# A change to a kernel

A Trainium2 kernel in Tile. Each change is traced through the code before it is run; then its result is given, and at the end why.

## The inputs

From the reference program:

~~~python
kernel_name = 'mk_conv_seq_d2_conv_nhwc64_547b87'
~~~

The reference program's inputs, by name, type and shape:

~~~text
x: float32 [8, 32, 32, 64]
L0_conv_W_curv: float32 [64, 64]
L0_conv_b_curv: float32 [64]
L0_conv_fn_gamma: float32 [64]
L0_conv_fn_beta: float32 [64]
L0_conv_W_det: float32 [64, 64]
L0_conv_b_det: float32 [64]
L0_conv_dw1: float32 [3, 3, 1, 64]
L0_conv_dw2: float32 [3, 3, 1, 64]
L0_conv_bn_gamma: float32 [64]
L0_conv_bn_beta: float32 [64]
L0_conv_W_coeff: float32 [128, 4]
L0_conv_b_coeff: float32 [4]
L0_conv_generators: float32 [4, 64, 64]
L0_conv_W_geo: float32 [384, 64]
L0_conv_b_geo: float32 [64]
L0_conv_W_hol: float32 [3, 64]
L0_conv_b_hol: float32 [64]
L0_conv_W_gate: float32 [64, 64]
L0_conv_b_gate: float32 [64]
L0_conv_layer_scale: float32 [64]
L1_conv_W_curv: float32 [64, 64]
L1_conv_b_curv: float32 [64]
L1_conv_fn_gamma: float32 [64]
L1_conv_fn_beta: float32 [64]
L1_conv_W_det: float32 [64, 64]
L1_conv_b_det: float32 [64]
L1_conv_dw1: float32 [3, 3, 1, 64]
L1_conv_dw2: float32 [3, 3, 1, 64]
L1_conv_bn_gamma: float32 [64]
L1_conv_bn_beta: float32 [64]
L1_conv_W_coeff: float32 [128, 4]
L1_conv_b_coeff: float32 [4]
L1_conv_generators: float32 [4, 64, 64]
L1_conv_W_geo: float32 [384, 64]
L1_conv_b_geo: float32 [64]
L1_conv_W_hol: float32 [3, 64]
L1_conv_b_hol: float32 [64]
L1_conv_W_gate: float32 [64, 64]
L1_conv_b_gate: float32 [64]
L1_conv_layer_scale: float32 [64]
~~~

## The kernel

This version passes the check below. Lines that stand in the diff are not repeated here, as marked.

~~~python
from contextlib import ExitStack
import concourse.bass as bass
import concourse.tile as tile
from concourse import mybir
from concourse._compat import with_exitstack
F32 = mybir.dt.float32
AF = mybir.ActivationFunctionType
ALU = mybir.AluOpType
# ... lines 9 to 15 stand in the diff
EPS = 1e-6
P = 128
NW = 341
O1, O2, O3, O4 = 1, 5, 21, 85
VW = NW + 16
# ... lines 21 to 238 stand in the diff
                t[:, O3:O4].rearrange("p (a b c) -> p a b c", a=4, b=4),
                q[:, O3:O4].rearrange("p (c b a) -> p a b c", a=4, b=4),
                -1.0,
            )
# ... lines 243 to 324 stand in the diff
            b1.unsqueeze(2).to_broadcast([P, 8, 4, 4]),
            ALU.mult,
        )
        v2 = v[:, 0:8, O2:O3]
        tt(v2, a2, b2, ALU.add)
        tt(v2, v2, t2.rearrange("p j a b -> p j (a b)"), ALU.add)
        v3 = v[:, 0:8, O3:O4]
        tt(
            v3.rearrange("p j (a b) -> p j a b", a=4),
            a1.unsqueeze(3).to_broadcast([P, 8, 4, 16]),
# ... lines 335 to 341 stand in the diff
            b1.unsqueeze(2).to_broadcast([P, 8, 16, 4]),
            ALU.mult,
        )
        tt(v3, v3, t3.rearrange("p (j c) -> p j c", j=8), ALU.add)
        tt(
            v[:, 0:8, O4:NW].rearrange("p j (a b) -> p j a b", a=16),
            a2.unsqueeze(3).to_broadcast([P, 8, 16, 16]),
# ... lines 349 to 370 stand in the diff
        if mi == 0:
            nc.vector.scalar_tensor_tensor(
# ... lines 373 to 498 stand in the diff
    half = np.kron(np.eye(2), np.ones((64, 64)))
    c[:, C_CEN : C_CEN + 128] = np.eye(128) - half / 64
    for q in range(4):
        for h in range(2):
            for g in range(4):
                c[32 * q + 4 * h + g, C_SEL + g * 128 + h * 64 : C_SEL + g * 128 + (h + 1) * 64] = 1.0
    for h in range(2):
        c[h * 64 : (h + 1) * 64, C_MV + h] = 1.0 / 64
        c[h * 64 : (h + 1) * 64, C_MC + h] = 0.01 / 64
        for j in range(32):
            c[h * 64 + h * 32 + j, C_IDH + j] = 1.0
    return c
def _layer(np, inputs, li):
    w = {k[len(f"L{li}_conv_") :]: np.asarray(v) for k, v in inputs.items() if k.startswith(f"L{li}_conv_")}
    geo = w["W_geo"].reshape(6, 64, 64)
    mats = [w["W_curv"], w["W_det"]] + [np.roll(w["W_det"], s, axis=1) for s in SHIFTS] + [w["W_gate"]]
    mats += list(geo) + [np.roll(geo[2 * i + 1], s, axis=0) for i, s in enumerate(SHIFTS)]
    mats += list(w["generators"]) + [g.T for g in w["generators"]]
    mats += [w["W_coeff"][:64], w["W_coeff"][64:]]
    pack = np.concatenate(mats, axis=1)
    vecs = [w["b_curv"], w["fn_gamma"], w["fn_beta"], w["b_det"]] + [np.roll(w["b_det"], s) for s in SHIFTS]
    vecs += [w[n] for n in ("bn_gamma", "bn_beta", "b_geo", "b_hol", "b_gate", "layer_scale")] + [w["W_hol"][0]]
    vec = np.concatenate(
        [np.stack(vecs, axis=1), w["dw1"].reshape(9, 64).T, w["dw2"].reshape(9, 64).T], axis=1
    )
    bco = np.zeros((P, 1), np.float32)
    for q in range(4):
        for h in range(2):
            bco[32 * q + 4 * h : 32 * q + 4 * h + 4, 0] = w["b_coeff"]
    return {"pack": pack, "vec": vec, "whol": w["W_hol"].reshape(192), "bco": bco}
def kernel(**inputs):
    import numpy as _np
    import concourse.bacc as _bacc
    import concourse.tile as _tile
    from concourse import mybir as _mybir
    from concourse.bass_utils import run_bass_kernel_spmd as _run
    nc = _bacc.Bacc("TRN2", target_bir_lowering=False, num_devices=1)
    arrays = {}
    def given(name, a):
        a = _np.ascontiguousarray(a)
        arrays[name] = a
        return nc.dram_tensor(name, a.shape, _mybir.dt.from_np(a.dtype), kind="ExternalInput").ap()
    x = given("in_x", _np.asarray(inputs["x"]).reshape(B * S, D))
    consts = given("in_const", _constants(_np))
    layers = [_layer(_np, inputs, li) for li in range(2)]
    args = [[given(f"in_{n}{li}", w[n]) for li, w in enumerate(layers)] for n in ("pack", "vec", "whol", "bco")]
    out = nc.dram_tensor("out_0", (B * S, D), _mybir.dt.float32, kind="ExternalOutput").ap()
    with _tile.TileContext(nc) as tc:
        conv_seq_kernel(tc, x, consts, *args, out)
    r = _run(nc, [arrays], core_ids=[0])
    return _np.asarray(r.results[0]["out_0"]).reshape(B, HH, WW, D)
~~~

## The check

Each version is built for the chip and then run in the instruction-level simulator with its race detector on. The run must end, and the outputs must be finite and agree with the reference within bounds. A version can fail by a data race, a semaphore race, a deadlock, NaN or inf, wrong values, a read of memory that it has not written, or a refusal by the build. The simulator fills memory that was never written with NaN and refuses most reads of bytes that still belong to an earlier tile. Tile gives a tile its slot at its first write; tiles of one tag take their slots in the order in which the code first writes them, while other ready work may be reordered; a deadlock over slots is found when the kernel is built.

## Change 1, to the kernel above

~~~diff
--- before.py
+++ after.py
@@ -9,7 +9,6 @@
 B, HH, WW, D = 8, 32, 32, 64
 S = HH * WW
 NB = B // 2
-NCH = 8
 CH = 512
 G = 4
 SHIFTS = (1, 2, 4)
@@ -21,218 +20,234 @@
 MT = ((0, 128), (128, 128), (256, 85))
 M_GEO, M_GEOR, M_GN, M_GT, M_END = 6, 12, 15, 19, 23
 NRAW = M_END * 64 + 8
-B_CURV, B_DET, B_R, B_GATE, B_GEO, B_G, B_END = 0, 1, 2, 5, 6, 9, 13
+B_CURV, B_DET, B_R, B_GATE, B_GEO, B_G, B_END = 0, 1, 2, 5, 6, 10, 14
 (V_BCURV, V_GAMMA, V_BETA, V_BDET, V_BR, V_BNG, V_BNB, V_BGEO, V_BHOL, V_BGATE, V_LS, V_WH0) = (
     0, 1, 2, 3, 4, 7, 8, 9, 10, 11, 12, 13)
 V_DW1, V_DW2, V_END = 14, 23, 32
 C_ID, C_CEN, C_SEL, C_MV, C_MC, C_IDH, C_END = 0, 128, 256, 768, 770, 772, 804
+K_MV, K_MC, K_IDH, K_END = 256, 258, 260, 292
 @with_exitstack
 def conv_seq_kernel(ctx: ExitStack, tc: tile.TileContext, x, consts, packs, vecs, whols, bcoefs, out):
     nc = tc.nc
     keep = ctx.enter_context(tc.tile_pool(name="keep", bufs=1))
     lay = ctx.enter_context(tc.tile_pool(name="lay", bufs=2))
-    big = ctx.enter_context(tc.tile_pool(name="big", bufs=2))
     work = ctx.enter_context(tc.tile_pool(name="work", bufs=2))
+    dram = ctx.enter_context(tc.tile_pool(name="dram", bufs=2, space=bass.MemoryType.DRAM))
     ps = ctx.enter_context(tc.tile_pool(name="ps", bufs=5, space=bass.MemoryType.PSUM))
     acc = ctx.enter_context(tc.tile_pool(name="acc", bufs=3, space=bass.MemoryType.PSUM))
     counter = [0]
     def name(s):
         counter[0] += 1
         return f"{s}_{counter[0]}"
-    def bank():
-        return ps.tile([P, CH], F32, tag="ps", name=name("ps"))
-    def small(n=CH):
-        return work.tile([P, n], F32, tag="small", name=name("small"), bufs=6)
-    def wide():
-        return work.tile([P, G, CH], F32, tag="wide", name=name("wide"))
-    cst = keep.tile([P, C_END], F32, tag="cst", name="cst")
-    nc.sync.dma_start(cst, consts)
+    def bank(s="ps"):
+        return ps.tile([P, CH], F32, tag="ps", name=name(s))
+    def small(s):
+        return work.tile([P, CH], F32, tag="small", name=name(s), bufs=12)
+    def wide(s):
+        return work.tile([P, G, CH], F32, tag="wide", name=name(s), bufs=4)
+    cst = keep.tile([P, K_END], F32, tag="cst", name="cst")
+    nc.sync.dma_start(cst[:, 0:256], consts[:, 0:256])
+    nc.scalar.dma_start(cst[:, 256:K_END], consts[:, C_MV:C_END])
     ident = cst[:, C_ID : C_ID + 128]
     center = cst[:, C_CEN : C_CEN + 128]
     eps_t = keep.tile([P, 1], F32, tag="eps", name="eps_t")
     nc.vector.memset(eps_t, EPS)
-    X = keep.tile([P, NCH * CH], F32, tag="X", name="X")
-    XN = keep.tile([P, NB, HH + 2, WW + 2], F32, tag="XN", name="XN")
-    Y1 = keep.tile([P, NB, HH + 2, WW + 2], F32, tag="Y1", name="Y1")
-    GEO = keep.tile([P, NCH * CH], F32, tag="GEO", name="GEO")
-    C8 = keep.tile([P, S], F32, tag="C8", name="C8")
-    for t in (XN, Y1):
-        nc.gpsimd.memset(t[:, :, 0, :], 0.0)
-        nc.gpsimd.memset(t[:, :, HH + 1, :], 0.0)
-        nc.gpsimd.memset(t[:, :, 1 : HH + 1, 0], 0.0)
-        nc.gpsimd.memset(t[:, :, 1 : HH + 1, WW + 1], 0.0)
-    def cols(k):
-        return slice(k * CH, (k + 1) * CH)
-    def rows(t, k):
-        r = 1 + (k % 2) * 16
-        return t[:, k // 2, r : r + 16, 1 : WW + 1]
-    def rows128(t, k, n):
-        r = 1 + (k % 2) * 16 + 4 * n
-        return t[:, k // 2, r : r + 4, 1 : WW + 1]
+    mv = keep.tile([P, 2, 32], F32, tag="mv", name="mv")
+    nc.vector.memset(mv, 0.0)
+    sel = keep.tile([P, 4, 128], F32, tag="sel", name="sel")
+    nc.vector.memset(sel, 0.0)
+    for i in range(4):
+        nc.scalar.dma_start(sel[32 * i : 32 * i + 32, i, :], consts[32 * i : 32 * i + 32, C_SEL : C_SEL + 128])
+    for i in range(2):
+        nc.vector.tensor_copy(mv[:, i, 0:8:4], cst[:, K_MV + 2 * i : K_MV + 2 * i + 2])
+    X = keep.tile([P, NB * S], F32, tag="X", name="X")
+    XNs = [keep.tile([P, HH + 2, WW + 2], F32, tag=f"XN{i}", name=f"XN{i}") for i in range(2)]
+    Y1s = [keep.tile([P, HH + 2, WW + 2], F32, tag=f"Y{i}", name=f"Y{i}") for i in range(2)]
+    for t in XNs + Y1s:
+        nc.gpsimd.memset(t[:, 0, :], 0.0)
+        nc.gpsimd.memset(t[:, HH + 1, :], 0.0)
+        nc.gpsimd.memset(t[:, 1 : HH + 1, 0], 0.0)
+        nc.gpsimd.memset(t[:, 1 : HH + 1, WW + 1], 0.0)
+    def cols(q, c):
+        return X[:, q * S + c * CH : q * S + (c + 1) * CH]
+    def rows(t, c):
+        return t[:, 1 + c * 16 : 17 + c * 16, 1 : WW + 1]
     def img(ap):
         return ap.rearrange("p (r w) -> p r w", w=WW)
-    xr = x.rearrange("(h c p n) d -> c p h n d", h=2, c=NCH, p=P)
-    outr = out.rearrange("(h c p n) d -> c p h (n d)", h=2, c=NCH, p=P)
-    def load_chunk(k):
-        xin = work.tile([P, 4, 2, 64], F32, tag="small", name=name("xin"), bufs=6)
-        for h in range(2):
-            nc.sync.dma_start(xin[:, :, h, :], xr[k, :, h])
+    xr = x.rearrange("(h c p n) d -> c p h n d", h=2, c=2 * NB, p=P)
+    outr = out.rearrange("(h c p n) d -> c p h (n d)", h=2, c=2 * NB, p=P)
+    def load_chunk(q, c):
+        xin = work.tile([P, 4, 2, 64], F32, tag="small", name=name("xin"), bufs=12)
+        for h in range(2):
+            (nc.sync, nc.scalar)[h].dma_start(xin[:, :, h, :], xr[2 * q + c, :, h])
         pt = bank()
         for n in range(4):
             nc.tensor.transpose(pt[:, n * 128 : (n + 1) * 128], xin[:, n].rearrange("p h d -> p (h d)"), ident)
         nc.vector.tensor_copy(
-            X[:, cols(k)].rearrange("p (t n) -> p n t", n=4), pt.rearrange("p (n t) -> p n t", n=4)
+            cols(q, c).rearrange("p (t n) -> p n t", n=4), pt.rearrange("p (n t) -> p n t", n=4)
         )
-    def store_chunk(k):
+    def store_chunk(q, c):
         pt = bank()
-        xv = X[:, cols(k)].rearrange("p (t n) -> p n t", n=4)
+        xv = cols(q, c).rearrange("p (t n) -> p n t", n=4)
         for n in range(4):
             nc.tensor.transpose(pt[:, n * 128 : (n + 1) * 128], xv[:, n, :], ident)
-        yo = work.tile([P, 2, 256], F32, tag="small", name=name("yo"), bufs=6)
-        pv = pt.rearrange("p (n h d) -> p h n d", n=4, h=2)
-        yv = yo.rearrange("p h (n d) -> p h n d", n=4)
-        nc.scalar.copy(yv[:, 0], pv[:, 0])
-        nc.vector.tensor_copy(yv[:, 1], pv[:, 1])
-        nc.sync.dma_start(outr[k], yo)
+        yo = work.tile([P, 2, 256], F32, tag="small", name=name("yo"), bufs=12)
+        nc.scalar.copy(yo.rearrange("p h (n d) -> p h n d", n=4), pt.rearrange("p (n h d) -> p h n d", n=4, h=2))
+        nc.sync.dma_start(outr[2 * q + c], yo)
     class Layer:
         pass
     def prepare(li):
         L = Layer()
-        raw = work.tile([P, NRAW], F32, tag="cbc", name=f"raw{li}")
+        rawt = wide(f"raw{li}")
+        raw = rawt.rearrange("p g n -> p (g n)")[:, 0:NRAW]
         vec = lay.tile([P, V_END], F32, tag="vec", name=f"vec{li}")
+        rolled = small(f"rolled{li}")[:, 0:384].rearrange("p (s t d) -> p s t d", s=3, t=2)
         for h in range(2):
             nc.sync.dma_start(raw[h * 64 : (h + 1) * 64, :], packs[li])
             nc.scalar.dma_start(vec[h * 64 : (h + 1) * 64, :], vecs[li])
+            for i, s in enumerate(SHIFTS):
+                g = packs[li][:, (M_GEO + 2 * i) * 64 : (M_GEO + 2 * i + 2) * 64].rearrange("p (t d) -> p t d", t=2)
+                nc.scalar.dma_start(rolled[h * 64 : h * 64 + 64 - s, i], g[s:64])
+                nc.scalar.dma_start(rolled[h * 64 + 64 - s : (h + 1) * 64, i], g[0:s])
         wh = lay.tile([P, 192], F32, tag="wh", name=f"wh{li}")
         nc.scalar.dma_start(wh, whols[li].partition_broadcast(P))
-        bco = lay.tile([P, 1], F32, tag="bco", name=f"bco{li}")
-        nc.scalar.dma_start(bco, bcoefs[li])
+        bco = lay.tile([8, 1], F32, tag="bco", name=f"bco{li}")
+        nc.scalar.dma_start(bco, bcoefs[li][0:8])
         m = raw[:, 0 : M_END * 64].rearrange("p (m d) -> p m d", d=64)
-        bd = lay.tile([P, B_END, 128], F32, tag="bd", name=f"bd{li}")
-        nc.gpsimd.memset(bd, 0.0)
+        bd = lay.tile([P, B_END, 64], F32, tag="bd", name=f"bd{li}")
+        tt = nc.vector.tensor_tensor
+        nc.scalar.copy(bd[:, B_CURV : B_DET + 1], m[:, 0:2])
+        nc.scalar.copy(bd[:, B_GATE], m[:, 5])
+        tt(bd[:, B_R : B_R + 3], m[:, 2:5], m[:, 1:2].to_broadcast([P, 3, 64]), ALU.add)
         geo = m[:, M_GEO : M_GEO + 6].rearrange("p (s t) d -> p t s d", t=2)
-        gdiff = work.tile([P, 3, 64], F32, tag="small", name=name("gdiff"), bufs=6)
-        nc.vector.tensor_sub(gdiff, geo[:, 1], m[:, M_GEOR : M_GEOR + 3])
-        ga = work.tile([P, G, 64], F32, tag="small", name=name("ga"), bufs=6)
-        nc.vector.tensor_sub(ga, m[:, M_GT : M_GT + G], m[:, M_GN : M_GN + G])
-        co = lay.tile([P, 2, 8], F32, tag="co", name=f"co{li}")
-        nc.vector.memset(co, 0.0)
-        for h in range(2):
-            r, c = slice(h * 64, (h + 1) * 64), slice(h * 64, (h + 1) * 64)
-            nc.scalar.copy(bd[r, 0:B_GEO, c], m[r, 0:6])
-            nc.vector.tensor_add(bd[r, B_GEO : B_GEO + 3, c], geo[r, 0], gdiff[r])
-            nc.vector.tensor_scalar_mul(bd[r, B_G : B_G + G, c], ga[r], 0.1)
-            nc.scalar.copy(co[r, 0, 4 * h : 4 * h + 4], raw[r, M_END * 64 : M_END * 64 + 4])
-            nc.vector.tensor_scalar_mul(
-                co[r, 1, 4 * h : 4 * h + 4], raw[r, M_END * 64 + 4 : M_END * 64 + 8], 0.1
-            )
+        kk = small("kk")[:, 0:192].rearrange("p (s d) -> p s d", s=3)
+        kr = small("kr")[:, 0:192].rearrange("p (s d) -> p s d", s=3)
+        tt(kk, geo[:, 1], m[:, M_GEOR : M_GEOR + 3], ALU.subtract)
+        tt(kk, kk, geo[:, 0], ALU.add)
+        tt(kr, rolled[:, :, 1], geo[:, 1], ALU.subtract)
+        tt(kr, kr, rolled[:, :, 0], ALU.add)
+        nc.vector.tensor_scalar_mul(bd[:, B_GEO : B_GEO + 3], kk, 0.5)
+        tt(kr, kr, kk, ALU.add)
+        tt(kr[:, 0], kr[:, 0], kr[:, 1], ALU.add)
+        tt(kr[:, 0], kr[:, 0], kr[:, 2], ALU.add)
+        nc.vector.tensor_scalar_mul(bd[:, B_GEO + 3], kr[:, 0], -0.5)
+        ga = small("ga")[:, 0:256].rearrange("p (g d) -> p g d", g=G)
+        tt(ga, m[:, M_GT : M_GT + G], m[:, M_GN : M_GN + G], ALU.subtract)
+        nc.vector.tensor_scalar_mul(bd[:, B_G : B_G + G], ga, 0.1)
         gw = lay.tile([P, G, 64], F32, tag="gw", name=f"gw{li}")
         nc.vector.tensor_scalar_mul(gw, ga, -0.1)
+        co = lay.tile([P, 3, 8], F32, tag="co", name=f"co{li}")
+        nc.vector.memset(co, 0.0)
+        for h in range(2):
+            r = slice(h * 64, (h + 1) * 64)
+            for f in range(2):
+                o = 4 * (h ^ f)
+                nc.scalar.copy(co[r, f, o : o + 4], raw[r, M_END * 64 : M_END * 64 + 4])
+            nc.vector.tensor_scalar_mul(
+                co[r, 2, 4 * h : 4 * h + 4], raw[r, M_END * 64 + 4 : M_END * 64 + 8], 0.1
+            )
+        br = lay.tile([P, 3], F32, tag="br", name=f"br{li}")
+        tt(br, vec[:, V_BR : V_BR + 3], vec[:, V_BDET : V_BDET + 1].to_broadcast([P, 3]), ALU.add)
         dw2 = lay.tile([P, 9], F32, tag="dw2", name=f"dw2_{li}")
         nc.vector.tensor_scalar_mul(dw2, vec[:, V_DW2 : V_DW2 + 9], vec[:, V_BNG : V_BNG + 1])
         hbc = lay.tile([P, 1], F32, tag="hbc", name=f"hbc{li}")
-        nc.vector.tensor_add(hbc, vec[:, V_BHOL : V_BHOL + 1], vec[:, V_BGEO : V_BGEO + 1])
-        nc.vector.tensor_add(hbc, hbc, vec[:, V_WH0 : V_WH0 + 1])
+        tt(hbc, vec[:, V_BHOL : V_BHOL + 1], vec[:, V_BGEO : V_BGEO + 1], ALU.add)
+        tt(hbc, hbc, vec[:, V_WH0 : V_WH0 + 1], ALU.add)
         nc.vector.tensor_scalar_mul(wh, wh, 1.0 / (S * D))
-        L.vec, L.wh, L.bco, L.bd, L.co, L.gw, L.dw2, L.hbc = vec, wh, bco, bd, co, gw, dw2, hbc
+        wh4 = lay.tile([P, 64], F32, tag="wh4", name=f"wh4_{li}")
+        nc.vector.tensor_scalar_mul(wh4, wh[:, 64:128], 0.5)
+        L.vec, L.wh, L.wh4, L.bco, L.bd, L.co, L.gw, L.dw2, L.hbc, L.br = vec, wh, wh4, bco, bd, co, gw, dw2, hbc, br
         return L
     def v1(L, i):
         return L.vec[:, i : i + 1]
-    def w(L, i):
-        return L.bd[:, i, :]
-    def stats_chunk(L, k, st):
-        pc = bank()
-        nc.tensor.matmul(pc, w(L, B_CURV), X[:, cols(k)], start=True, stop=True)
-        nc.scalar.activation(rows(Y1, k), img(pc), AF.Tanh, bias=v1(L, V_BCURV))
-        px = bank()
-        nc.tensor.matmul(px, center, X[:, cols(k)], start=True, stop=True)
-        nc.vector.tensor_copy(rows(XN, k), img(px))
-        sq = small()
-        nc.scalar.activation(sq, px, AF.Square)
-        t2 = small()
-        nc.gpsimd.tensor_mul(img(t2), rows(Y1, k), rows(Y1, k))
-        for n in range(4):
-            c = (4 * k + n) * 2
-            nc.tensor.matmul(
-                st[:, c : c + 2], sq[:, n * 128 : (n + 1) * 128], cst[:, C_MV : C_MV + 2], start=True, stop=True
-            )
-            nc.tensor.matmul(
-                st[:, 64 + c : 66 + c], t2[:, n * 128 : (n + 1) * 128], cst[:, C_MC : C_MC + 2], start=True, stop=True
-            )
-    def rden_all(st):
-        sq = work.tile([P, 128], F32, tag="rd", name=name("rd"))
-        nc.scalar.activation(sq, st[:, 0:128], AF.Sqrt, bias=eps_t)
-        r = work.tile([P, 64], F32, tag="rr", name=name("rr"))
-        nc.vector.scalar_tensor_tensor(r, sq[:, 64:128], 1.0, sq[:, 0:64], ALU.add, ALU.mult)
-        nc.vector.reciprocal(r, r)
-        return r
+    def halves(specs):
+        first = True
+        for h in range(2):
+            for o, wt, mov, flip, start, stop in specs:
+                r = slice(h * 64, (h + 1) * 64)
+                t = (h ^ flip) * 64
+                ins = nc.tensor.matmul(o[t : t + 64], wt[r], mov[r], start=start, stop=stop)
+                if not first:
+                    tc.keep_in_program_order(ins)
+                first = False
     def words(L):
         gw, bd = L.gw, L.bd
-        w2 = work.tile([64, 16, 64], F32, tag="w2", name=name("w2"), bufs=1)
+        w2 = wide("w2").rearrange("p g n -> p (g n)")[:, 0:1024].rearrange("p (w d) -> p w d", d=64)
         for a0 in (0, 2):
             p2 = bank()
             for a in (a0, a0 + 1):
-                nc.tensor.matmul(
-                    p2[0:64, (a - a0) * 256 : (a - a0 + 1) * 256],
-                    bd[0:64, B_G + a, 0:64],
-                    gw[0:64].rearrange("p g d -> p (g d)"),
-                    start=True,
-                    stop=True,
-                )
-            nc.vector.tensor_copy(
-                w2[:, a0 * 4 : a0 * 4 + 8, :].rearrange("p w d -> p (w d)"), p2[0:64, :]
-            )
-        T8 = work.tile([P, 3, NW], F32, tag="T8", name=name("T8"), bufs=1)
+                halves([(p2[:, (a - a0) * 256 : (a - a0 + 1) * 256], bd[:, B_G + a], gw.rearrange("p g d -> p (g d)"),
+                         0, True, True)])
+            nc.vector.tensor_copy(w2[:, a0 * 4 : a0 * 4 + 8, :].rearrange("p w d -> p (w d)"), p2)
+            yield
         pq = [acc.tile([P, CH], F32, tag="acc", name=name("pq")) for _ in MT]
-        def evacuate(i, dst, src):
-            if i % 2:
+        evacuated = [0]
+        def evacuate(dst, src):
+            evacuated[0] += 1
+            if evacuated[0] % 2:
                 nc.scalar.copy(dst, src)
             else:
                 nc.vector.tensor_copy(dst, src)
-        for h2 in range(2):
-            W = big.tile([P, 16, NW], F32, tag="big", name=name("W"))
+        for quarter in range(4):
+            W = work.tile([P, 8, NW], F32, tag="v", name=name("W"))
             def js(jh):
-                j0 = jh * 32 + h2 * 16
-                return slice(j0, j0 + 16)
-            nc.gpsimd.tensor_copy(W[:, :, 0], cst[:, C_IDH + h2 * 16 : C_IDH + h2 * 16 + 16])
+                j0 = jh * 32 + quarter * 8
+                return slice(j0, j0 + 8)
+            nc.gpsimd.tensor_copy(W[:, :, 0], cst[:, K_IDH + quarter * 8 : K_IDH + quarter * 8 + 8])
             for jh in range(2):
                 r = slice(jh * 64, (jh + 1) * 64)
                 nc.gpsimd.tensor_copy(W[r, :, O1:O2], gw[r, :, js(jh)].rearrange("p g j -> p j g"))
             def product(dst, lefts, right):
                 n = right.shape[1]
-                pw = bank()
-                for jh in range(2):
-                    for i, left in enumerate(lefts):
-                        nc.tensor.matmul(
-                            pw[jh * 64 : (jh + 1) * 64, i * n * 16 : (i + 1) * n * 16],
-                            left,
-                            right[:, :, js(jh)],
-                            start=True,
-                            stop=True,
-                        )
-                nw = n * len(lefts)
-                evacuate(dst // 32, W[:, :, dst : dst + nw], pw[:, 0 : nw * 16].rearrange("p (w j) -> p j w", j=16))
-            letters = [bd[0:64, B_G + a, 0:64] for a in range(G)]
-            product(O2, letters, gw[0:64])
-            for a in (0, 2):
-                product(O3 + 16 * a, letters[a : a + 2], w2)
-            for ab in range(0, 16, 2):
-                lefts = [w2[:, (i % 4) * 4 + i // 4, :] for i in (ab, ab + 1)]
+                half = len(lefts) // 2
+                pws = [bank(), bank()]
+                for i in range(half):
+                    for rt in range(2):
+                        left = lefts[rt * half + i]
+                        r = slice(rt * 64, (rt + 1) * 64)
+                        for jh in range(2):
+                            nc.tensor.matmul(
+                                pws[rt][jh * 64 : (jh + 1) * 64, i * n * 8 : (i + 1) * n * 8],
+                                left[r],
+                                right[r, :, js(jh)],
+                                start=True,
+                                stop=True,
+                            )
+                nw = n * half
+                for rt in range(2):
+                    evacuate(
+                        W[:, :, dst + rt * nw : dst + (rt + 1) * nw],
+                        pws[rt][:, 0 : nw * 8].rearrange("p (w j) -> p j w", j=8),
+                    )
+            letters = [bd[:, B_G + a] for a in range(G)]
+            product(O2, letters, gw)
+            product(O3, letters, w2)
+            yield
+            for ab in range(0, 16, 8):
+                lefts = [w2[:, (i % 4) * 4 + i // 4, :] for i in range(ab, ab + 8)]
                 product(O4 + 16 * ab, lefts, w2)
+                yield
             for mi, (m0, mn) in enumerate(MT):
-                for j in range(16):
+                for j in range(8):
                     nc.tensor.matmul(
-                        pq[mi][0:mn, 0:NW],
+                        pq[mi][0:mn, m0:NW],
                         W[:, j, m0 : m0 + mn],
-                        W[:, j, :],
-                        start=(h2 == 0 and j == 0),
-                        stop=(h2 == 1 and j == 15),
+                        W[:, j, m0:NW],
+                        start=(quarter == 0 and j == 0),
+                        stop=(quarter == 3 and j == 7),
                     )
+            yield
+        for mi, mj in ((0, 1), (0, 2), (1, 2)):
+            (m0, mn), (n0, nn) = MT[mi], MT[mj]
+            t = small("mirror")
+            evacuate(t[0:mn, 0:nn], pq[mi][0:mn, n0 : n0 + nn])
+            nc.tensor.transpose(pq[mj][0:nn, m0 : m0 + mn], t[0:mn, 0:nn], ident[0:mn, 0:mn])
+        T8 = lay.tile([P, 3, NW], F32, tag="T8", name=name("T8"))
         for mi, (m0, mn) in enumerate(MT):
             q, t = pq[mi][0:mn], T8[0:mn, mi]
-            nc.scalar.copy(t[:, 0:1], q[:, 0:1])
+            nc.vector.tensor_copy(t[:, 0:1], q[:, 0:1])
             nc.vector.tensor_scalar_mul(t[:, O1:O2], q[:, O1:O2], -1.0)
-            nc.scalar.copy(
+            nc.vector.tensor_copy(
                 t[:, O2:O3].rearrange("p (a b) -> p a b", a=4), q[:, O2:O3].rearrange("p (b a) -> p a b", a=4)
             )
             nc.vector.tensor_scalar_mul(
@@ -243,82 +258,170 @@
             tv = t[:, O4:NW].rearrange("p (a b c d) -> p a b c d", a=4, b=4, c=4)
             qv = q[:, O4:NW].rearrange("p (d c b a) -> p a b c d", a=4, b=4, c=4)
             for a in range(4):
-                evacuate(a, tv[:, a], qv[:, a])
-        return T8
-    def mid_chunk(L, k, rden):
-        pr = bank()
-        for n in range(4):
-            c = (4 * k + n) * 2
+                nc.scalar.copy(tv[:, a], qv[:, a])
+        L.T8 = T8
+        yield
+    class Unit:
+        pass
+    def normalise(U):
+        L, q, XN = U.L, U.q, U.XN
+        st = bank("st")
+        U.cv = []
+        for c in range(2):
+            xk = cols(q, c)
+            pc = bank()
+            halves([(pc, L.bd[:, B_CURV], xk, 0, True, True)])
+            cv = small("cv")
+            nc.scalar.activation(cv, pc, AF.Tanh, bias=v1(L, V_BCURV))
+            U.cv.append(cv)
+            px = bank()
+            nc.tensor.matmul(px, center, xk, start=True, stop=True)
+            sq = small("sq")
+            nc.scalar.activation(sq, px, AF.Square)
+            nc.scalar.copy(rows(XN, c), img(px))
+            t2 = small("t2")
+            nc.gpsimd.tensor_mul(t2, cv, cv)
+            for i in range(4):
+                n = slice(i * 128, (i + 1) * 128)
+                nc.tensor.matmul(
+                    st[32 * i : 32 * i + 32, c * 128 : (c + 1) * 128], mv[:, 0], sq[:, n], start=True, stop=True
+                )
+            for i in range(4):
+                n = slice(i * 128, (i + 1) * 128)
+                nc.tensor.matmul(
+                    st[32 * i : 32 * i + 32, 256 + c * 128 : 256 + (c + 1) * 128], mv[:, 1], t2[:, n],
+                    start=True, stop=True,
+                )
+            yield
+        dev = small("dev")
+        nc.scalar.activation(dev, st, AF.Sqrt, bias=eps_t)
+        rden = work.tile([P, 256], F32, tag="rden", name=name("rden"), bufs=2)
+        nc.vector.scalar_tensor_tensor(rden, dev[:, 256:512], 1.0, dev[:, 0:256], ALU.add, ALU.mult)
+        nc.vector.reciprocal(rden, rden)
+        for c in range(2):
+            pr = bank()
+            for i in range(4):
+                nc.tensor.matmul(
+                    pr[:, i * 128 : (i + 1) * 128], sel[:, i], rden[:, c * 128 : (c + 1) * 128], start=True, stop=True
+                )
+            xn = rows(XN, c)
+            nc.vector.tensor_mul(xn, xn, img(pr))
+            nc.scalar.activation(xn, xn, AF.Identity, bias=v1(L, V_BETA), scale=v1(L, V_GAMMA))
+        yield
+    def features(U):
+        L, q, XN = U.L, U.q, U.XN
+        C8 = work.tile([8, S + 8], F32, tag="C8", name=name("C8"), bufs=1)
+        xn = [rows(XN, c) for c in range(2)]
+        pd = [bank(), bank()]
+        halves([(pd[c], L.bd[:, B_DET], xn[c], c, True, True) for c in range(2)])
+        sq = []
+        for c in range(2):
+            det = small("det")
+            nc.scalar.activation(det, pd[c], AF.Identity, bias=v1(L, V_BDET))
+            sq.append(wide("sq"))
+            nc.scalar.activation(sq[c][:, 3], pd[c], AF.Square, bias=v1(L, V_BDET))
+            p8 = bank()
+            o8 = p8[0:8, :]
+            nc.tensor.matmul(o8, L.co[:, c], det, start=True, stop=False)
+            nc.tensor.matmul(o8, L.co[:, 2], U.cv[c], start=False, stop=True)
+            nc.scalar.activation(C8[:, c * CH : (c + 1) * CH], o8, AF.Tanh, bias=L.bco)
+        yield
+        nc.vector.tensor_copy(C8[:, S : S + 8], C8[:, 0:8])
+        cd = dram.tile([2, G, S], F32, tag="cd", name=name("cd"), bufs=4)
+        nc.sync.dma_start(cd.rearrange("h g s -> (h g) s"), C8[:, 0:S])
+        U.cb = []
+        for c, f in ((0, 0), (1, 1), (1, 0)):
+            cb = work.tile([P, G, CH], F32, tag="cb", name=name("cb"), bufs=4)
             for h in range(2):
-                nc.tensor.matmul(
-                    pr[h * 64 : (h + 1) * 64, n * 128 : (n + 1) * 128],
-                    rden[:, c + h : c + h + 1].to_broadcast([P, 64]),
-                    ident,
-                    start=True,
-                    stop=True,
+                nc.sync.dma_start(
+                    cb[h * 64 : (h + 1) * 64], cd[h ^ f, :, c * CH : (c + 1) * CH].partition_broadcast(64)
                 )
-        xn = rows(XN, k)
-        nc.vector.tensor_mul(xn, xn, img(pr))
-        nc.vector.tensor_scalar(xn, xn, v1(L, V_GAMMA), v1(L, V_BETA), ALU.mult, ALU.add)
-        pd = bank()
-        nc.tensor.matmul(pd, w(L, B_DET), xn, start=True, stop=True)
-        det = small()
-        nc.scalar.activation(det, pd, AF.Identity, bias=v1(L, V_BDET))
-        q = k // 2
-        p8 = bank()
-        o8 = p8[32 * q : 32 * q + 8, :]
-        nc.tensor.matmul(o8, L.co[:, 0, :], det, start=True, stop=False)
-        nc.tensor.matmul(o8, L.co[:, 1, :], rows(Y1, k), start=False, stop=True)
-        nc.scalar.activation(
-            C8[32 * q : 32 * q + 8, (k % 2) * CH : (k % 2 + 1) * CH],
-            o8,
-            AF.Tanh,
-            bias=L.bco[32 * q : 32 * q + 8],
-        )
-        pp = wide()
+            U.cb.append(cb)
+        pt = bank()
+        for j in range(11):
+            nc.tensor.transpose(pt[:, j * 8 : j * 8 + 8], C8[:, j : j + 1017 : 8], ident[0:8, 0:8])
+        ct = work.tile([P, 11, 8], F32, tag="ct", name=name("ct"), bufs=2)
+        nc.vector.tensor_copy(ct.rearrange("p j c -> p (j c)"), pt[:, 0:88])
+        u1 = work.tile([P, 10, 8], F32, tag="u1", name=name("u1"), bufs=2)
+        nc.vector.tensor_add(u1, ct[:, 0:10], ct[:, 1:11])
+        U.ct, U.u1 = ct, u1
+        yield
         for i in range(3):
-            pr = bank()
-            nc.tensor.matmul(pr, w(L, B_R + i), xn, start=True, stop=True)
-            nc.vector.scalar_tensor_tensor(pp[:, i], pr, v1(L, V_BR + i), det, ALU.add, ALU.mult)
-        pg = bank()
-        for i in range(3):
-            nc.tensor.matmul(pg, w(L, B_GEO + i), pp[:, i], start=(i == 0), stop=(i == 2))
-        nc.scalar.copy(GEO[:, cols(k)], pg)
-    def bring_coefficients():
-        ct = work.tile([P, 16, B, G], F32, tag="ct", name=name("ct"), bufs=1)
-        for q in range(NB):
-            pt = bank()
-            cv = C8[32 * q : 32 * q + 8, :].rearrange("p (t j) -> p j t", j=8)
-            for j in range(8):
-                nc.tensor.transpose(
-                    pt[:, j * 8 : j * 8 + 8], cv[:, j, :], ident[32 * q : 32 * q + 8, 32 * q : 32 * q + 8]
-                )
-            nc.vector.tensor_copy(
-                ct[:, 0:8].rearrange("p j (h q) g -> p q j h g", h=2)[:, q],
-                pt[:, 0:64].rearrange("p (j h g) -> p j h g", j=8, h=2),
+            pr = [bank(), bank()]
+            halves([(pr[c], L.bd[:, B_R + i], xn[c], c, True, True) for c in range(2)])
+            for c in range(2):
+                nc.scalar.activation(sq[c][:, i], pr[c], AF.Square, bias=L.br[:, i : i + 1])
+            yield
+        pg = [bank(), bank()]
+        for i in range(4):
+            halves([(pg[c], L.bd[:, B_GEO + i], sq[c][:, i], c, i == 0, i == 3) for c in range(2)])
+        GEO = work.tile([P, 2, CH], F32, tag="GEO", name=name("GEO"), bufs=2)
+        for c in range(2):
+            nc.scalar.copy(GEO[:, c], pg[c])
+        U.GEO = GEO
+        yield
+    def convolve(U):
+        L, XN, Y1 = U.L, U.XN, U.Y1
+        def tap(t, i):
+            return t[:, i // 3 : i // 3 + HH, i % 3 : i % 3 + WW]
+        xi, yi = XN[:, 1 : HH + 1, 1 : WW + 1], Y1[:, 1 : HH + 1, 1 : WW + 1]
+        nc.vector.tensor_scalar_mul(yi, tap(XN, 0), v1(L, V_DW1))
+        yield
+        for i in range(1, 9):
+            nc.vector.scalar_tensor_tensor(yi, tap(XN, i), v1(L, V_DW1 + i), yi, ALU.mult, ALU.add)
+            yield
+        nc.scalar.activation(xi, xi, AF.Identity, bias=v1(L, V_BNB), scale=-1.0)
+        for i in range(9):
+            nc.vector.scalar_tensor_tensor(xi, tap(Y1, i), L.dw2[:, i : i + 1], xi, ALU.mult, ALU.add)
+            yield
+    def exchanged(src, s):
+        t = small(s)
+        d = t if len(src.shape) == 2 else img(t)
+        for h in range(2):
+            nc.sync.dma_start(d[h * 64 : (h + 1) * 64], src[(1 - h) * 64 : (2 - h) * 64])
+        return t
+    def spread(cb, xk):
+        u = wide("u")
+        if len(xk.shape) == 2:
+            nc.vector.tensor_mul(u, cb, xk.unsqueeze(1).to_broadcast([P, G, CH]))
+        else:
+            nc.vector.tensor_mul(
+                u.rearrange("p g (r w) -> p g r w", w=WW),
+                cb.rearrange("p g (r w) -> p g r w", w=WW),
+                xk.unsqueeze(1).to_broadcast([P, G, CH // WW, WW]),
             )
-        nc.sync.dma_start(ct[0 : P - 1, 8:16], ct[1:P, 0:8])
-        nc.sync.dma_start(ct[P - 1 : P, 8:16], ct[0:1, 0:8])
-        u1 = work.tile([P, 10, B, G], F32, tag="u1", name=name("u1"), bufs=1)
-        nc.vector.tensor_add(u1, ct[:, 0:10], ct[:, 1:11])
-        return ct, u1
-    def word_coefficients(b, ct, u1):
+        return u
+    def apply(L, us, flips, more=()):
+        pa = [bank(), bank()]
+        for g in range(G):
+            halves([(pa[c], L.bd[:, B_G + g], us[c][:, g], flips[c], g == 0, g == G - 1 and not more)
+                    for c in range(2)])
+        for i, pair in enumerate(more):
+            halves([(pa[c], ident_on_halves, pair[c][0], pair[c][1], False, i == len(more) - 1) for c in range(2)])
+        return pa
+    idh = keep.tile([P, 64], F32, tag="idh", name="idh")
+    for h in range(2):
+        r = slice(h * 64, (h + 1) * 64)
+        nc.vector.tensor_copy(idh[r], ident[r, r])
+    ident_on_halves = idh
+    def word_coefficients(U, b):
+        ct, u1 = U.ct, U.u1
+        bs = slice(4 * b, 4 * b + 4)
         tt = nc.vector.tensor_tensor
         u2 = work.tile([P, 10, 4, 4], F32, tag="u2", name=name("u2"))
         tt(
             u2,
-            ct[:, 0:10, b, :].unsqueeze(3).to_broadcast([P, 10, 4, 4]),
-            ct[:, 1:11, b, :].unsqueeze(2).to_broadcast([P, 10, 4, 4]),
+            ct[:, 0:10, bs].unsqueeze(3).to_broadcast([P, 10, 4, 4]),
+            ct[:, 1:11, bs].unsqueeze(2).to_broadcast([P, 10, 4, 4]),
             ALU.mult,
         )
         u2f = u2.rearrange("p j a b -> p j (a b)")
-        v = big.tile([P, 12, VW], F32, tag="big", name=name("v"))
+        v = work.tile([P, 8, NW], F32, tag="v", name=name("v"))
         nc.gpsimd.memset(v[:, 0:8, 0:1], 1.0)
-        a1, b1 = u1[:, 0:8, b, :], u1[:, 2:10, b, :]
+        a1, b1 = u1[:, 0:8, bs], u1[:, 2:10, bs]
         a2, b2 = u2f[:, 0:8], u2f[:, 2:10]
         tt(v[:, 0:8, O1:O2], a1, b1, ALU.add)
-        tmp = small()
-        t2 = tmp[:, 0:128].rearrange("p (j a b) -> p j a b", j=8, a=4)
+        t2 = small("t2v")[:, 0:128].rearrange("p (j a b) -> p j a b", j=8, a=4)
         tt(
             t2,
             a1.unsqueeze(3).to_broadcast([P, 8, 4, 4]),
@@ -335,7 +438,7 @@
             b2.unsqueeze(2).to_broadcast([P, 8, 4, 16]),
             ALU.mult,
         )
-        t3 = small()
+        t3 = small("t3v")
         tt(
             t3.rearrange("p (j a b) -> p j a b", j=8, b=4),
             a2.unsqueeze(3).to_broadcast([P, 8, 16, 4]),
@@ -349,22 +452,20 @@
             b2.unsqueeze(2).to_broadcast([P, 8, 16, 16]),
             ALU.mult,
         )
-        nc.scalar.copy(v[:, 0:8, NW:VW], a2)
-        nc.sync.dma_start(v[0 : P - 1, 8:12, :], v[1:P, 0:4, :])
-        nc.scalar.dma_start(v[P - 1 : P, 8:12, :], v[0:1, 0:4, :])
-        return v
-    def correlate(v, mi):
+        pv = work.tile([P, 4, VW], F32, tag="pv", name=name("pv"))
+        for a, z, a_from in ((0, 112, 1), (112, P - 1, 113), (P - 1, P, 0)):
+            nc.sync.dma_start(pv[a:z, :, 0:NW], v[a_from : a_from + z - a, 0:4])
+        tt(pv[:, :, NW:VW], a2[:, 0:4], a2[:, 4:8], ALU.add)
+        tt(pv[:, :, 0:NW], pv[:, :, 0:NW], v[:, 0:4], ALU.add)
+        return v, pv
+    def correlate(U, b, v, pv, mi):
         m0, mn = MT[mi]
         n = VW if mi == 0 else NW
         pc = acc.tile([P, CH], F32, tag="acc", name=name("pc"))
-        for j in range(8):
-            nc.tensor.matmul(
-                pc[0:mn, 0:n], v[:, j, m0 : m0 + mn], v[:, j + 4, 0:n], start=(j == 0), stop=(j == 7)
-            )
-        return pc
-    def contract(b, mi, pc, T8, R, R2):
-        mn = MT[mi][1]
-        dump = small()
+        for j in range(4):
+            nc.tensor.matmul(pc[0:mn, 0:n], v[:, 4 + j, m0 : m0 + mn], pv[:, j, 0:n], start=(j == 0), stop=(j == 3))
+        T8, R, R2, RC = U.L.T8, U.R, U.R2, U.RC
+        dump = small("dump")
         nc.vector.scalar_tensor_tensor(
             dump[0:mn, 0:NW], pc[0:mn, 0:NW], 1.0, T8[0:mn, mi], ALU.mult, ALU.mult, accum_out=R[0:mn, mi, b : b + 1]
         )
@@ -373,126 +474,111 @@
                 dump[0:1, NW:VW], pc[0:1, NW:VW], 1.0, T8[0:1, 0, O2:O3], ALU.mult, ALU.mult,
                 accum_out=R2[0:1, b : b + 1],
             )
-    def conv_steps(L):
-        steps = []
-        def tap(t, bb, i):
-            return t[:, bb, i // 3 : i // 3 + HH, i % 3 : i % 3 + WW]
-        def inner(t, bb):
-            return t[:, bb, 1 : HH + 1, 1 : WW + 1]
-        def first(bb):
-            nc.vector.tensor_scalar_mul(inner(Y1, bb), tap(XN, bb, 0), v1(L, V_DW1))
-        def one(bb, i):
-            nc.vector.scalar_tensor_tensor(
-                inner(Y1, bb), tap(XN, bb, i), v1(L, V_DW1 + i), inner(Y1, bb), ALU.mult, ALU.add
-            )
-            if i == 8:
-                nc.scalar.activation(inner(XN, bb), inner(XN, bb), AF.Identity, bias=v1(L, V_BNB), scale=-1.0)
-        def two(bb, i):
-            nc.vector.scalar_tensor_tensor(
-                inner(XN, bb), tap(Y1, bb, i), L.dw2[:, i : i + 1], inner(XN, bb), ALU.mult, ALU.add
-            )
-        for bb in range(NB):
-            steps.append(lambda bb=bb: first(bb))
-            steps += [lambda bb=bb, i=i: one(bb, i) for i in range(1, 9)]
-            steps += [lambda bb=bb, i=i: two(bb, i) for i in range(9)]
-        return steps
-    def broadcast_coefficient(k, g):
-        q = k // 2
-        pb = bank()
-        nc.tensor.matmul(
-            pb,
-            cst[32 * q : 32 * q + 8, C_SEL + g * 128 : C_SEL + (g + 1) * 128],
-            C8[32 * q : 32 * q + 8, (k % 2) * CH : (k % 2 + 1) * CH],
-            start=True,
-            stop=True,
-        )
-        return pb
-    def apply_generators(L, u):
-        pa = bank()
-        for g in range(G):
-            nc.tensor.matmul(pa, w(L, B_G + g), u[:, g], start=(g == 0), stop=(g == G - 1))
-        return pa
-    def skip_and_traces(L, T8, ct, u1):
-        R = work.tile([P, 3, B], F32, tag="R", name=name("R"), bufs=1)
-        nc.vector.memset(R, 0.0)
-        R2 = work.tile([1, B], F32, tag="R2", name=name("R2"), bufs=1)
-        conv = conv_steps(L)
-        waiting = []
-        v = None
-        for i in range(NCH + 1):
-            before, v = v, None
-            if i < NCH:
-                v = word_coefficients(i, ct, u1)
-                cbc = work.tile([P, G, CH], F32, tag="cbc", name=name("cbc"))
-                for g in range(G):
-                    nc.scalar.copy(cbc[:, g], broadcast_coefficient(i, g))
-            for it in range(3):
-                if i < NCH:
-                    xk = X[:, cols(i)]
-                    u = wide()
-                    nc.vector.tensor_mul(u, cbc, xk.unsqueeze(1).to_broadcast([P, G, CH]))
-                    pa = apply_generators(L, u)
-                if before is not None:
-                    pc = correlate(before, it)
-                    waiting.append((i - 1, it, pc))
-                for step in conv[:3]:
-                    step()
-                conv = conv[3:]
-                if i < NCH:
-                    nc.vector.scalar_tensor_tensor(xk, pa, -0.1, xk, ALU.mult, ALU.add)
-                while len(waiting) > (1 if i < NCH else 0):
-                    b, mi, pc = waiting.pop(0)
-                    contract(b, mi, pc, T8, R, R2)
-        return R, R2
-    def hol_bias(L, R, R2):
+        nc.vector.tensor_mul(RC[0:mn, mi, b : b + 1], pc[0:mn, 0:1], T8[0:mn, mi, 0:1])
+    def hol_bias(U):
+        L, R, R2, RC = U.L, U.R, U.R2, U.RC
         ph = bank()
         for h in range(2):
-            o = ph[h * 64 : (h + 1) * 64, 0:NB]
-            bs = slice(h * NB, (h + 1) * NB)
-            nc.tensor.matmul(o, L.wh[:, 128:192], R[:, 0, bs], start=True, stop=False)
-            nc.tensor.matmul(o, L.wh[:, 128:192], R[:, 1, bs], start=False, stop=False)
-            nc.tensor.matmul(o, L.wh[:, 128:192], R[:, 2, bs], start=False, stop=False)
-            nc.tensor.matmul(o, L.wh[0:1, 64:128], R[0:1, 0, bs], start=False, stop=False)
+            o = ph[h * 64 : (h + 1) * 64, 0:1]
+            bs = slice(h, h + 1)
+            for mi, (m0, mn) in enumerate(MT):
+                nc.tensor.matmul(o, L.wh[0:mn, 128:192], R[0:mn, mi, bs], start=(mi == 0), stop=False)
+                nc.tensor.matmul(o, L.wh4[0:mn], RC[0:mn, mi, bs], start=False, stop=False)
+            nc.tensor.matmul(o, L.wh4[0:1], R[0:1, 0, bs], start=False, stop=False)
             nc.tensor.matmul(o, L.wh[0:1, 0:64], R2[0:1, bs], start=False, stop=True)
-        hb = work.tile([P, NB], F32, tag="hb", name=name("hb"), bufs=1)
-        nc.vector.tensor_scalar(hb, ph[:, 0:NB], L.hbc, None, ALU.add)
+        hb = work.tile([P, 1], F32, tag="hb", name=name("hb"))
+        nc.vector.tensor_scalar(hb, ph[:, 0:1], L.hbc, None, ALU.add)
         return hb
-    def last_chunk(L, k, hb):
-        cx = rows(XN, k)
-        both = small()
-        nc.gpsimd.tensor_add(img(both), cx, img(GEO[:, cols(k)]))
-        u = wide()
-        for g in range(G):
-            nc.vector.tensor_mul(img(u[:, g]), img(broadcast_coefficient(k, g)), cx)
-        pa = apply_generators(L, u)
-        stream = small()
-        nc.vector.scalar_tensor_tensor(stream, pa, hb[:, k // 2 : k // 2 + 1], both, ALU.add, ALU.add)
-        pg = bank()
-        nc.tensor.matmul(pg, w(L, B_GATE), stream, start=True, stop=True)
-        gate = small()
-        nc.scalar.activation(gate, pg, AF.Sigmoid, bias=v1(L, V_BGATE))
-        nc.vector.scalar_tensor_tensor(gate, gate, v1(L, V_LS), stream, ALU.mult, ALU.mult)
-        nc.gpsimd.tensor_add(X[:, cols(k)], X[:, cols(k)], gate)
-    for k in range(NCH):
-        load_chunk(k)
-    L = prepare(0)
-    for li in range(2):
-        st = bank()
-        for k in range(NCH):
-            stats_chunk(L, k, st)
-        rden = rden_all(st)
-        T8 = words(L)
-        after = prepare(1) if li == 0 else None
-        for k in range(NCH):
-            mid_chunk(L, k, rden)
-        ct, u1 = bring_coefficients()
-        R, R2 = skip_and_traces(L, T8, ct, u1)
-        hb = hol_bias(L, R, R2)
-        for k in range(NCH):
-            last_chunk(L, k, hb)
-            if li == 1:
-                store_chunk(k)
-        L = after
+    def advance(U):
+        L, q, XN = U.L, U.q, U.XN
+        U.R = work.tile([P, 3, 2], F32, tag="R", name=name("R"))
+        U.R2 = work.tile([1, 2], F32, tag="R2", name=name("R2"))
+        U.RC = work.tile([P, 3, 2], F32, tag="RC", name=name("RC"))
+        cba, cbf, cbn = U.cb
+        xs = [cols(q, c) for c in range(2)]
+        xf = exchanged(xs[1], "xf")
+        pa = apply(L, [spread(cba, xs[0]), spread(cbf, xf)], (0, 1))
+        yield
+        v0 = word_coefficients(U, 0)
+        yield
+        y1 = [small("y1"), small("y1")]
+        us = []
+        for c, cb in enumerate((cba, cbn)):
+            us.append(spread(cb, pa[c]))
+            nc.scalar.mul(y1[c], pa[c], 300.0)
+        pa = apply(L, us, (0, 1))
+        yield
+        v1_ = word_coefficients(U, 1)
+        for mi in range(3):
+            correlate(U, 0, *v0, mi)
+        yield
+        y2 = [small("y2"), small("y2")]
+        us = []
+        for c, cb in enumerate((cba, cbf)):
+            us.append(spread(cb, pa[c]))
+            nc.scalar.mul(y2[c], pa[c], -30.0)
+        pa = apply(L, us, (0, 1), more=([(y2[0], 0), (y2[1], 1)], [(y1[0], 0), (y1[1], 0)]))
+        yield
+        for mi in range(3):
+            correlate(U, 1, *v1_, mi)
+        cx = [rows(XN, c) for c in range(2)]
+        cf = exchanged(cx[1], "cf")
+        yield
+        for c in range(2):
+            nc.vector.scalar_tensor_tensor(xs[c], pa[c], -0.001, xs[c], ALU.mult, ALU.add)
+        hb = hol_bias(U)
+        yield
+        us = [spread(cba, cx[0]), spread(cbf, cf)]
+        pa = apply(L, us, (0, 1), more=([(cx[0], 0), (cf, 1)], [(U.GEO[:, 0], 0), (U.GEO[:, 1], 0)]))
+        yield
+        for c in range(2):
+            stream = small("stream")
+            nc.scalar.activation(stream, pa[c], AF.Identity, bias=hb)
+            pg = bank()
+            halves([(pg, L.bd[:, B_GATE], stream, 0, True, True)])
+            gate = small("gate")
+            nc.scalar.activation(gate, pg, AF.Sigmoid, bias=v1(L, V_BGATE))
+            nc.vector.scalar_tensor_tensor(gate, gate, v1(L, V_LS), stream, ALU.mult, ALU.mult)
+            nc.gpsimd.tensor_add(xs[c], xs[c], gate)
+            yield
+        if U.last:
+            for c in range(2):
+                store_chunk(q, c)
+        yield
+    def weave(main, side, ratio):
+        for _ in main:
+            for _ in range(ratio):
+                if next(side, 0) == 0:
+                    pass
+        for _ in side:
+            pass
+    def chain(*gs):
+        for g in gs:
+            yield from g
+    units = []
+    for n in range(2 * NB):
+        U = Unit()
+        U.n, U.q, U.last, U.XN, U.Y1 = n, n % NB, n >= NB, XNs[n % 2], Y1s[n % 2]
+        units.append(U)
+    def begin(U):
+        return chain(normalise(U), features(U), convolve(U))
+    load_chunk(0, 0)
+    load_chunk(0, 1)
+    Ls = [prepare(0)]
+    for q in range(1, NB):
+        load_chunk(q, 0)
+        load_chunk(q, 1)
+    Ls.append(prepare(1))
+    for U in units:
+        U.L = Ls[U.n // NB]
+    weave(begin(units[0]), words(Ls[0]), 1)
+    for n, U in enumerate(units):
+        sides = []
+        if n + 1 < len(units):
+            sides.append(begin(units[n + 1]))
+        if n == 1:
+            sides.append(words(Ls[1]))
+        weave(advance(U), chain(*sides), 3)
 def _constants(np):
     c = np.zeros((P, C_END), np.float32)
     c[:, C_ID : C_ID + 128] = np.eye(128)
~~~

### Trace

1. Hunks in order.
- Constants: `NCH` goes; `B_G, B_END` become 10, 14; `K_*` index a shorter `cst` of 292 columns.
- Pools: `big` goes, a DRAM pool comes; tags `small` 12 slots, `wide` 4, `cb` 4, `v` 2, `pv` 2; `ps` 5 banks and `acc` 3 banks stay.
- New `mv`, `sel`, `XNs`, `Y1s`, `idh`; `prepare` builds `bd` as [P,14,64], `rolled`, `br`, `wh4`.
- `halves`: K=64 matmuls on row tiles 0 and 64.
- `words` becomes a generator with four quarters, triangular `pq` and mirror transposes.
- `normalise`, `features`, `convolve`, `advance` are per-unit generators; `correlate` absorbs `contract`; the memset of `R` goes.
- The driver weaves `advance(n)` with `begin(n+1)` at ratio 3, plus `words(Ls[1])` at n=1.

2. SBUF bytes per partition.
- keep: cst 1168→1184, eps 32, mv 256, sel 2048, X 16384, four padded images 4×4624 (4640 each) 18560, idh 256: 38720.
- lay, one slot: vec 128, wh 768, bco 32, bd 3584, gw 1024, co 96, br 32, dw2 64, hbc 32, wh4 256, T8 4096 = 10112; two slots 20224.
- work: small 24576, wide 32768, v 2×10912 = 21824, rden 2048, C8 4128, cb 32768, ct 704, u1 640, GEO 8192, u2 1280, pv 2×5728 = 11456, R/R2/RC/hb 256: 140640.
- Total 199584, against roughly 208 KiB (212992) usable by the Trainium skill's "SBUF — State Buffer". About 13 KiB spare.

3. Does the removed `R` memset leave an unwritten read? `hol_bias` now reads `R[0:mn, mi, bs]` and `RC[0:mn, mi, bs]`, the rows `correlate` writes for b=0,1; mi=2 stops at row 85 on both sides. `R2[0:1,b]` is written under `if mi == 0`. Closed.

4. `pv`: DMAs cover rows 0:112 from 1:113, 112:127 from 113:128, 127:128 from 0:1; `pv[:, :, NW:VW]` is written by `tt`. `ct` transposes read `C8[:, j : j+1017 : 8]`, 128 elements, last index 10+1016 = 1026 < 1032, and columns 1024:1032 come from the wrap copy. `st` gets four quadrants × 512 columns over c=0,1. `sel[:, 0]` picks rows 0 and 4, which `mv[:, i, 0:8:4]` fills. `pq[1][:, 0:128]`, `pq[2][0:85, 0:256]` come from the mirrors. Each read has its writer.

5. Row tiles in one bank. The Trainium skill's "PSUM — Partial Sum Buffer" states that two row tiles of one tiling mode writing one bank × quadrant together collide. In `halves`, h=0 writes `o[flip*64:]` and h=1 the other half, so quadrants differ. In `apply` with `more`, `(y2[1], 1)` is followed by `(y1[1], 0)` in `pa[1]`: y2 h=1 (row tile 64) writes partitions 0:64, then `pa[0]` h=0, then y1 h=0 (row tile 0) writes `pa[1][0:64]`. Same bank and quadrants, different row tile, only program order between. The same page also quotes the vendor as barring row tiles from one bank at all. A possible conflict, timing-dependent.

6. Weave positions. `advance` has 10 yields, so 30 side steps are interleaved. `begin` yields: normalise 3, features 6, convolve 18 = 27. At n=1 steps 28–30 are words: two `a0` yields, then quarter 0 up to `product(O3…)`, after main's last yield. `ps` check: `st` lives across side steps 1–3, all after one main yield, with `pa` (2 banks) live: st, pa×2, and two rotating. Fits 5. `acc`: `pq` takes 3 after all correlates of unit 1; the next `pc` comes after T8 is written. Fits.

7. `cb`, 4 slots. `features(n+1)` step 5 (after main yield 2) writes three `cb` tiles while unit n holds `cba, cbf, cbn`. New tile 1 takes the free slot. New tile 2 needs a release: `cbn` is last read in main segment 3 (`enumerate((cba, cbn))`), which needs `pa` and `wide` slots. New tile 3 needs `cba` or `cbf`, last read in segment 8: `spread(cba, cx[0]), spread(cbf, cf)`. So the third DMA pair waits for segment 8. `cf` is `exchanged` on `nc.sync`, written later in the code; Tile may reorder ready work ahead of a write that waits on a slot, and `cf` has tag `small`, not `cb`. No reader of the new `cb` tiles precedes `advance(n+1)`. No cycle provided `small` and `wide` progress.

8. `wide`, 4 slots, in write order for n: uA,uB (seg 1, freed by apply); sq0,sq1 (side step 4, after yield 2; live to step 9, after yield 3); uC,uD (seg 3): four live. Step 9 reads sq, needing `pr`/`pg` banks only. Seg 5 uE,uF follow. Fits. At start: raw0, raw1 freed in `prepare`; w2 first written at side step 1, sq0, sq1 later: 3 live.

9. `ps` around seg 3 to 5: `pa` of seg 1 live through side steps 1–6: pd×2 plus p8 makes 5; `pd[0]` frees after its two activations. Step 6 `pr`×2. `pa` of seg 3 lives until seg 5; steps 7–9 need `pr`×2 then `pg`×2. 4 live. In the first weave, words products take 2 banks per product within a step, `st` live over steps: 3–5. Fits.

10. `small`, 12 slots: cv×2 live to step 4; y1×2, cf long-lived; the rest transient. At most about 8 live. `v`: v0, v1_ are 2 slots; `W` follows after both correlates. `ct`, `u1` 2 slots, `GEO` 2 slots: unit n and n+1. `lay` holds two layers.

11. Image hazards: `begin(n+1)` uses the other `XN`; `X` columns of unit n+1 at n=3 are q=0, finished by `advance(0)`. `T8` for layer 1 is set at n=1, before unit 4.

12. Values. geo: det·r = ½((det+r)² − det² − r²); `B_R` and `br` hold the sums; Σ r²·K equals det²·rolled K. `kr` = roll(geo0) + roll(geo1) − geo1; the second roll of `GEOR` (np.roll by s) undone by `g[s:64]` gives geo1, so `kr` is K rolled. With r[d]=det[d−s], K[d+s] is the weight, matching `g[s:64]`. Skip: three steps give x −0.3Ax +0.03A²x −0.001A³x; y1·300·−0.001 = −0.3, y2·−30·−0.001 = +0.03. Flips: seg 1 gives `pa[1]` normal, seg 3 flipped, seg 5 normal; `cbn`, `cbf`, and y flags agree. `sq[1]` is flipped and `pg[1]` flips back; `co[:,1]` is swapped. The folded correlation relies on the symmetry of the trace form, consistent with `wh4` = ½ on both R row 0 and `RC`.

13. Forecast. Space, written bytes and slot counts close. The riskiest access is the flip change into `pa[1]` in step 5, guarded only by `tc.keep_in_program_order(ins)` within each `halves` call; the line exists to order these row-tile writes, and the opposite quadrants separate most pairs. Next in risk is the `cb` wait of step 7, closed by the segment-8 release. No certain fault is shown, so a pass is expected, with a bank conflict as the main alternative.

Verdict before the run: it passes the check (chance of passing: 57 in 100).

### Result

The version failed with a data race.

~~~text
PsumBankConflict: PSUM bank conflict (core 0): PE WRITE(ps_188_1185) and the earlier PE WRITE(ps_188_1185) both use PSUM bank 0, partitions 0-31, and nothing orders them: the earlier instruction is PE instruction #549 and engine PE is only synchronized with PE instructions through #519. PSUM collision: two Tensor Engine matmuls from different row tiles (stationary operands at SBUF partitions 64 and 0, tiling mode 64x64) write the same PSUM bank quadrant (partitions 0-63 and 0-63) without ordering. The PE array runs different row tiles of one tiling mode concurrently; on trn2 this is NRT error 1004 (PSUM_COLLISION) at 4 or more fp32 columns per matmul and silently wrong sums at 1-2 columns.
Prior Instruction I-1205 :  PE Matmult out=[dt.float32@ps_188_1185_set:[[512, 64], [1, 512]]] in=[dt.float32@y2_184_1177_set+32768:[[512, 64], [1, 512]], dt.float32@idh_108_set+4096:[[64, 64], [1, 64]]] start_tensor_calc=False stop_tensor_calc=False tile_size=(64, 64) tile_position=(64, 0) 
Current Instruction I-1207 :  PE Matmult out=[dt.float32@ps_188_1185_set:[[512, 64], [1, 512]]] in=[dt.float32@y1_160_1066_set:[[512, 64], [1, 512]], dt.float32@idh_108_set:[[64, 64], [1, 64]]] start_tensor_calc=False stop_tensor_calc=True tile_size=(64, 64) tile_position=(0, 0) 
~~~

## Trying a fix

Step 5 found it: I-1205 is `y2` at tile (64, 0), I-1207 is `y1` at (0, 0), both in partitions 0-63 of `ps_188_1185`, `pa[1]`. `U.GEO[:, 1]` after `cf` repeats it. With only issue order between the writes, each bank half needs one row tile, so here every `pa[1]` term gets flip 1.

~~~diff
--- before.py
+++ after.py
@@ -355,5 +355,5 @@
         pg = [bank(), bank()]
         for i in range(4):
-            halves([(pg[c], L.bd[:, B_GEO + i], sq[c][:, i], c, i == 0, i == 3) for c in range(2)])
+            halves([(pg[c], L.bd[:, B_GEO + i], sq[c][:, i], 0, i == 0, i == 3) for c in range(2)])
         GEO = work.tile([P, 2, CH], F32, tag="GEO", name=name("GEO"), bufs=2)
         for c in range(2):
@@ -502,9 +502,8 @@
         v0 = word_coefficients(U, 0)
         yield
-        y1 = [small("y1"), small("y1")]
         us = []
         for c, cb in enumerate((cba, cbn)):
             us.append(spread(cb, pa[c]))
-            nc.scalar.mul(y1[c], pa[c], 300.0)
+            nc.vector.scalar_tensor_tensor(xs[c], pa[c], -0.3, xs[c], ALU.mult, ALU.add)
         pa = apply(L, us, (0, 1))
         yield
@@ -518,5 +517,5 @@
             us.append(spread(cb, pa[c]))
             nc.scalar.mul(y2[c], pa[c], -30.0)
-        pa = apply(L, us, (0, 1), more=([(y2[0], 0), (y2[1], 1)], [(y1[0], 0), (y1[1], 0)]))
+        pa = apply(L, us, (0, 1), more=([(y2[0], 0), (y2[1], 1)],))
         yield
         for mi in range(3):
@@ -530,5 +529,5 @@
         yield
         us = [spread(cba, cx[0]), spread(cbf, cf)]
-        pa = apply(L, us, (0, 1), more=([(cx[0], 0), (cf, 1)], [(U.GEO[:, 0], 0), (U.GEO[:, 1], 0)]))
+        pa = apply(L, us, (0, 1), more=([(cx[0], 0), (cf, 1)], [(U.GEO[:, 0], 0), (U.GEO[:, 1], 1)]))
         yield
         for c in range(2):
~~~

The first `pa` is in normal order, so adding -0.3 times it to `xs` replaces `y1`. `GEO[:, 1]` now stays flipped and enters with flip 1. Every half of each `pa` bank then has one row tile. Two `small` tiles go and none is added; the `xs` write must wait for the reads by `spread` and `exchanged`, which precede it in the code. The remaining risk is a later fault that the stop hid, in the trace algebra. Chance of passing: 77 in 100.

The patched version passed the check.

The pass confirms the patch; it was not run on a chip. It cures the fault: each 64-partition half of `pa[1]` now receives one row tile. The `y1` and `GEO` hunks ran together, so the run proves neither alone. Given up is the `y1` term's accumulation in PSUM: VectorE adds it to `xs` in an extra pass, and for `xs[1]` that write waits for the `xf` DMAs. No further place with a flip change shows.

## Why change 1 failed

The rule is in the message and in the Trainium skill's "PSUM — Partial Sum Buffer": two TensorE writes from different row tiles of one tiling mode into one bank × quadrant collide unless software synchronises them. The earlier kernel used block-diagonal matmuls over all 128 partitions here, so it had no second row tile.

On a chip an overlap of the two writes gives error 1004 at four or more columns, and these write 512 (not run). The vendor sentence quoted on that page bars different row tiles from accessing one bank at the same time, in any quadrant, which is wider than the message. The repair still shares banks by quadrant, and the simulator pass does not settle that.

The trace in hindsight. Step 5 named the exact pair and then ended "A possible conflict, timing-dependent." The check fails on missing order, not on an unlucky schedule, and the pair arises in every unit, so the fault was certain.

Step 13 excused it: "the line exists to order these row-tile writes". That assumed `tc.keep_in_program_order(ins)` makes one matmul wait for another to finish. The message shows no synchronisation between the two. `halves` skips the line only for each call's first matmul (`if not first`). I-1207 is the second matmul of its call, so the line was applied to it, and the pair still had no order that the check accepts.

No step visited the same flip change at `(cf, 1)` followed by `(U.GEO[:, 1], 0)`. Step 5 also overstates the vendor's sentence: "barring row tiles from one bank at all" drops its words "at the same time".

Step 6 miscounts. `advance` has 11 yields, so 33 side steps interleave. Steps 28–30 follow the tenth yield, not the last.

The `cb` wait of step 7 is untouched by the patch, and the patched version passed.

To carry over. When matmuls are split into row tiles (K=64 here) that write shared PSUM tiles, list for each bank × quadrant which row tile writes it, within a call and across calls. If the row tile changes within one tiling mode with only issue order between the writes, count it as a certain race.
